# A change to a kernel

A Trainium2 kernel in raw Bass. Each change is traced through the code before it is run; then its result is given, and at the end why.

## The inputs

The reference program's inputs, by name, type and shape:

~~~text
dense_ctx: float32 [512, 16]
ids: int32 [512, 39]
tbl_0: float32 [125000, 16]
tbl_1: float32 [125000, 16]
tbl_2: float32 [125000, 16]
tbl_3: float32 [12500, 16]
tbl_4: float32 [12500, 16]
tbl_5: float32 [12500, 16]
tbl_6: float32 [125000, 16]
tbl_7: float32 [12500, 16]
tbl_8: float32 [125000, 16]
tbl_9: float32 [12500, 16]
tbl_10: float32 [1250, 16]
tbl_11: float32 [12500, 16]
tbl_12: float32 [125000, 16]
tbl_13: float32 [1000, 16]
tbl_14: float32 [12500, 16]
tbl_15: float32 [125000, 16]
tbl_16: float32 [12500, 16]
tbl_17: float32 [125000, 16]
tbl_18: float32 [125000, 16]
tbl_19: float32 [125000, 16]
tbl_20: float32 [125000, 16]
tbl_21: float32 [125000, 16]
tbl_22: float32 [125000, 16]
tbl_23: float32 [125000, 16]
tbl_24: float32 [1250, 16]
tbl_25: float32 [1000, 16]
tbl_26: float32 [1250, 16]
tbl_27: float32 [1000, 16]
tbl_28: float32 [1000, 16]
tbl_29: float32 [12500, 16]
tbl_30: float32 [12500, 16]
tbl_31: float32 [1000, 16]
tbl_32: float32 [1000, 16]
tbl_33: float32 [1000, 16]
tbl_34: float32 [1250, 16]
tbl_35: float32 [1000, 16]
tbl_36: float32 [1000, 16]
tbl_37: float32 [1000, 16]
tbl_38: float32 [12500, 16]
W_top1: float32 [400, 512]
b_top1: float32 [512]
W_top2: float32 [512, 256]
b_top2: float32 [256]
W_top3: float32 [256, 1]
L0_rec_W0: float32 [128, 1521]
L0_rec_b0: float32 [128]
L0_rec_W1: float32 [128, 4992]
L0_rec_b1: float32 [128]
L0_rec_W2: float32 [128, 4992]
L0_rec_b2: float32 [128]
~~~

## The kernel

This version passes the check below.

~~~python
from contextlib import ExitStack
import concourse.bass as bass
from concourse import mybir
B, F, D, H = 512, 39, 16, 128
P = 128
COLS = 512
TILES_PER_GROUP = COLS // P
GROUPS = B * D // COLS
TILES = GROUPS * TILES_PER_GROUP
GB = COLS // D
TB = P // D
QUARTERS = B // P
FD = F * D
J1 = F + 1
SHIFTS = F // 2 + 1
PER_BLOCK = P // F
BLOCKS = -(-SHIFTS // PER_BLOCK)
ROWS = [F * min(PER_BLOCK, SHIFTS - PER_BLOCK * b) for b in range(BLOCKS)]
PAIRS = PER_BLOCK * F
LO = 64
STACK = LO + F
UNITS = COLS // H
CHUNKS = -(-F // UNITS)
WIDTH = [min(UNITS, F - UNITS * c) for c in range(CHUNKS)]
T_BANKS = 5
ACT_CHUNKS = [0, 1, 3, 4, 6, 7, 9]
DVE_CHUNKS = [c for c in range(CHUNKS) if c not in ACT_CHUNKS]
NA, ND = len(ACT_CHUNKS), len(DVE_CHUNKS)
RED = 4
HR = H // RED
X0_COPIES = 5
W2_SLOT = 5
W2_LOADS = -(-F // W2_SLOT)
W2_SLOTS = 3
PIECES = [(0, 2), (2, 3), (3, 4)]
TOP1, TOP2 = 512, 256
M1, M2 = TOP1 // P, TOP2 // P
SEL_AT = [8 + 3 * b for b in range(BLOCKS)]
PAIR_AT = [11 + 3 * b for b in range(BLOCKS)]
def tower_program(nc, ids, tables, dense_t, pair_a, pair_b, w1, w2, b0, b1, b2,
                  top1, top_b1, top2, top_b2, top3, select, consts, out):
    f32, f32r, i32 = mybir.dt.float32, mybir.dt.float32r, mybir.dt.int32
    ALU = mybir.AluOpType
    ACT = mybir.ActivationFunctionType
    AX = mybir.AxisListType
    ctx = ExitStack()
    with ctx:
        def sb(name, shape, dt=f32):
            return ctx.enter_context(nc.sbuf_tensor(name, shape, dt))
        def pb(name, shape):
            return ctx.enter_context(nc.psum_tensor(name, shape, f32))
        def sem(name):
            return ctx.enter_context(nc.semaphore(name))
        idx = sb("idx", [P, QUARTERS * F], i32)
        emb = sb("emb", [P, 2, FD])
        emb_dram = nc.dram_tensor("emb_scratch", (B, FD), f32, kind="Internal").ap()
        rep = sb("rep", [PAIRS, COLS])
        raw = sb("raw", [STACK, COLS])
        stack = sb("stack", [STACK, COLS], f32r)
        x0t = sb("x0t", [P, TILES_PER_GROUP, J1])
        diag = sb("diag", [P, 2, TB, J1])
        pairs = sb("pairs", [PAIRS, 2, COLS])
        x1 = sb("x1", [P, COLS])
        x1_hi = sb("x1_hi", [P, COLS], f32r)
        x1_lo = sb("x1_lo", [P, COLS], f32r)
        prod = sb("prod", [P, 2, J1, H])
        x2 = sb("x2", [P, 2, H])
        G = sb("G", [P, J1, B])
        w1_hi = sb("w1_hi", [P, F * H], f32r)
        w1_lo = sb("w1_lo", [P, F * H], f32r)
        w2_ring = sb("w2_ring", [P, W2_SLOTS, W2_SLOT * H])
        w_pair = sb("w_pair", [PAIRS, BLOCKS, H])
        sel = sb("sel", [STACK, BLOCKS * PAIRS + J1], f32r)
        mask = sb("mask", [P, TB])
        z0 = sb("z0", [P, B])
        z2 = sb("z2", [P, B])
        dense = sb("dense", [D, B])
        bias = sb("bias", [P, 2 + M1 + M2])
        bias16 = sb("bias16", [P, 1])
        w3 = sb("w3", [P, M2])
        y = sb("y", [1, B])
        flat_g = G[:, :, :].rearrange("p j b -> p (j b)")
        w1_raw = flat_g[:, 0:F * H]
        at = F * H
        pair_a_raw = flat_g[0:PAIRS, at:at + BLOCKS * H]
        at += BLOCKS * H
        pair_b_raw = flat_g[0:PAIRS, at:at + BLOCKS * H]
        at += BLOCKS * H
        sel_raw = flat_g[0:STACK, at:at + BLOCKS * PAIRS + J1]
        flat_p = prod[:, :, :, :].rearrange("p a j h -> p (a j h)")
        wt1 = flat_p[:, 0:4 * TOP1].rearrange("p (c n) -> p c n", c=4)
        wt2 = flat_p[:, 4 * TOP1:4 * TOP1 + M1 * TOP2].rearrange("p (c n) -> p c n", c=M1)
        at = 4 * TOP1 + M1 * TOP2
        h1 = flat_p[:, at:at + M1 * B].rearrange("p (c n) -> p c n", c=M1)
        at += M1 * B
        h2 = flat_p[:, at:at + M2 * B].rearrange("p (c n) -> p c n", c=M2)
        t_bank = [pb(f"t_bank{i}", [P, COLS]) for i in range(T_BANKS)]
        sel_bank = pb("sel_bank", [P, COLS])
        x1_bank = pb("x1_bank", [P, COLS])
        small_bank = pb("small_bank", [P, COLS])
        g_psum = small_bank[:, 0:TB * J1].rearrange("p (b j) -> p b j", b=TB)
        x0t_psum = small_bank[:, TB * J1:TB * J1 + J1]
        ids_loaded = sem("ids_loaded")
        w_loaded = sem("w_loaded")
        small_loaded = sem("small_loaded")
        raw_zeroed = sem("raw_zeroed")
        ones_set = sem("ones_set")
        bias16_ready = sem("bias16_ready")
        gathered = [sem(f"gathered{q}") for q in range(QUARTERS)]
        emb_stored = [sem(f"emb_stored{q}") for q in range(QUARTERS)]
        w_split_hi = sem("w_split_hi")
        w_split_lo = sem("w_split_lo")
        sel_ready = sem("sel_ready")
        wpair_ready = sem("wpair_ready")
        x0_loaded = sem("x0_loaded")
        stack_hi = sem("stack_hi")
        stack_lo = sem("stack_lo")
        x0t_mm = sem("x0t_mm")
        x0t_ready = sem("x0t_ready")
        sel_mm = sem("sel_mm")
        pair_ready = sem("pair_ready")
        pair_mm = sem("pair_mm")
        x1_ready = sem("x1_ready")
        x1_hi_ready = sem("x1_hi_ready")
        x1_lo_ready = sem("x1_lo_ready")
        z0_ready = sem("z0_ready")
        t_mm = sem("t_mm")
        act_scaled = sem("act_scaled")
        dve_scaled = sem("dve_scaled")
        summed = sem("summed")
        diag_ready = sem("diag_ready")
        g_mm = sem("g_mm")
        g_copied = sem("g_copied")
        w2_loaded = [sem(f"w2_loaded{i}") for i in range(W2_SLOTS)]
        w2_used = sem("w2_used")
        z2_ready = sem("z2_ready")
        top_loaded = sem("top_loaded")
        top_mm = sem("top_mm")
        h_ready = sem("h_ready")
        y_ready = sem("y_ready")
        y_stored = sem("y_stored")
        block = ctx.enter_context(nc.Block())
        def scaled_before(t, c):
            tile, chunk = (t, c - T_BANKS) if c >= T_BANKS else (t - 1, c - T_BANKS + CHUNKS)
            if chunk in ACT_CHUNKS:
                return act_scaled, tile * NA + (ACT_CHUNKS.index(chunk) + 1)
            return dve_scaled, tile * ND + (DVE_CHUNKS.index(chunk) + 1)
        @block.sync
        def _(sp):
            sp.dma_start(idx[:, :].rearrange("p (q f) -> p q f", q=QUARTERS),
                         ids.rearrange("(q p) f -> p q f", p=P)).then_inc(ids_loaded, 16)
            sp.dma_start(sel_raw, select).then_inc(w_loaded, 16)
            sp.dma_start(pair_a_raw, pair_a).then_inc(w_loaded, 16)
            sp.dma_start(pair_b_raw, pair_b).then_inc(w_loaded, 16)
            sp.dma_start(w1_raw, w1).then_inc(w_loaded, 16)
            for slot in range(2):
                sp.dma_start(prod[:, slot, F, :], b1.to_broadcast([P, H])).then_inc(small_loaded, 16)
            sp.dma_start(mask[:, :], consts).then_inc(small_loaded, 16)
            sp.dma_start(bias[:, 0:1], b0).then_inc(small_loaded, 16)
            sp.dma_start(bias[:, 1:2], b2).then_inc(small_loaded, 16)
            sp.dma_start(bias[:, 2:2 + M1], top_b1).then_inc(small_loaded, 16)
            sp.dma_start(bias[:, 2 + M1:], top_b2).then_inc(small_loaded, 16)
            sp.dma_start(w3[:, :], top3).then_inc(small_loaded, 16)
            sp.dma_start(dense[:, :], dense_t).then_inc(small_loaded, 16)
            for i in range(W2_SLOTS):
                sp.dma_start(w2_ring[:, i, :], w2[:, i * W2_SLOT * H:(i + 1) * W2_SLOT * H]).then_inc(w2_loaded[i], 16)
            sp.wait_ge(raw_zeroed, 1)
            def load_x0(g):
                src = emb_dram[bass.ds(g * GB, GB), :].rearrange("b (f d) -> f b d", d=D)
                for dst, row in ((rep, 0), (rep, F), (rep, 2 * F), (raw, 0), (raw, LO)):
                    sp.dma_start(dst[row:row + F, :].rearrange("f (b d) -> f b d", d=D), src).then_inc(x0_loaded, 16)
            for q in range(QUARTERS):
                sp.wait_ge(emb_stored[q], 16)
                if q == 0:
                    load_x0(0)
                with sp.Fori(max(q * GROUPS // QUARTERS, 1), (q + 1) * GROUPS // QUARTERS) as g:
                    sp.wait_ge(pair_ready, g * BLOCKS)
                    sp.wait_ge(stack_lo, g)
                    load_x0(g)
            sp.wait_ge(summed, TILES * RED)
            for c in range(3):
                sp.dma_start(wt1[:, c, :], top1[c * P:(c + 1) * P, :]).then_inc(top_loaded, 16)
            sp.dma_start(wt1[0:D, 3, :], top1[3 * P:3 * P + D, :]).then_inc(top_loaded, 16)
            sp.dma_start(wt2, top2.rearrange("(c p) n -> p c n", p=P)).then_inc(top_loaded, 16)
            for i in range(W2_SLOTS, W2_LOADS):
                n = min(W2_SLOT, F - i * W2_SLOT)
                sp.wait_ge(w2_used, i - W2_SLOTS + 1)
                sp.dma_start(w2_ring[:, i % W2_SLOTS, 0:n * H],
                             w2[:, i * W2_SLOT * H:(i * W2_SLOT + n) * H]).then_inc(w2_loaded[i % W2_SLOTS], 16)
            sp.wait_ge(y_ready, 1)
            sp.dma_start(out.rearrange("b o -> o b"), y[:, :]).then_inc(y_stored, 16)
            sp.wait_ge(y_stored, 16)
        @block.gpsimd
        def _(pool):
            pool.memset(raw[:, :], 0.0).then_inc(raw_zeroed, 1)
            pool.memset(x0t[:, :, :], 1.0).then_inc(ones_set, 1)
            pool.wait_ge(ids_loaded, 16)
            def gather(q, f):
                if q >= 2 and f == 0:
                    pool.wait_ge(emb_stored[q - 2], 16)
                pool.indirect_dma_start(
                    out=emb[:, q % 2, f * D:(f + 1) * D], out_offset=None, in_=tables[f],
                    in_offset=bass.IndirectOffsetOnAxis(ap=idx[:, q * F + f:q * F + f + 1], axis=0),
                ).then_inc(gathered[q], 16)
            def store(q):
                pool.wait_ge(gathered[q], 16 * F)
                pool.dma_start(emb_dram[q * P:(q + 1) * P, :], emb[:, q % 2, :]).then_inc(emb_stored[q], 16)
            def diagonal(t, slot, first):
                pool.wait_ge(x0t_ready, t + 1)
                if not first:
                    pool.wait_ge(g_mm, t - 1)
                pool.tensor_tensor(
                    diag[:, slot % 2, :, :],
                    x0t[:, slot:slot + 1, :].to_broadcast([P, TB, J1]),
                    mask[:, :].unsqueeze(2).to_broadcast([P, TB, J1]), ALU.mult).then_inc(diag_ready, 1)
            for f in range(F):
                gather(0, f)
            store(0)
            pool.wait_ge(small_loaded, 16 * 9)
            per_quarter = TILES // QUARTERS
            share = -(-F // (per_quarter - 1))
            for q in range(QUARTERS - 1):
                for i in range(per_quarter):
                    for f in range(i * share, min((i + 1) * share, F)):
                        gather(q + 1, f)
                    if i * share < F <= (i + 1) * share:
                        store(q + 1)
                    t = q * per_quarter + i
                    diagonal(t, t % TILES_PER_GROUP, t < 2)
            with pool.Fori(GROUPS - GROUPS // QUARTERS, GROUPS) as g:
                for s in range(TILES_PER_GROUP):
                    diagonal(g * TILES_PER_GROUP + s, s, False)
        @block.tensor
        def _(pe):
            def select_pairs(g, b):
                if b == 0:
                    pe.wait_ge(stack_lo, g + 1)
                if not (b == 0 and isinstance(g, int) and g == 0):
                    pe.wait_ge(pair_ready, g * BLOCKS + b)
                pe.matmul(sel_bank[0:ROWS[b], :], sel[:, b * PAIRS:b * PAIRS + ROWS[b]], stack[:, :],
                          start=True, stop=True).then_inc(sel_mm, 1)
            def pair_product(g, b):
                pe.wait_ge(pair_ready, g * BLOCKS + (b + 1))
                if b == 0 and not (isinstance(g, int) and g == 0):
                    pe.wait_ge(x1_ready, g)
                pe.matmul(x1_bank[:, :], w_pair[0:ROWS[b], b, :], pairs[0:ROWS[b], b % 2, :],
                          start=b == 0, stop=b == BLOCKS - 1).then_inc(pair_mm, 1)
            def transpose_x0(g, s, copied=None):
                if s == 0:
                    pe.wait_ge(stack_lo, g + 1)
                if not (s == 0 and isinstance(g, int) and g == 0):
                    pe.wait_ge(x0t_ready, g * TILES_PER_GROUP + s)
                if copied is not None:
                    pe.wait_ge(g_copied, copied)
                pe.matmul(x0t_psum, stack[:, s * P:(s + 1) * P], sel[:, BLOCKS * PAIRS:],
                          start=True, stop=True).then_inc(x0t_mm, 1)
            def g_product(t, slot, transposed):
                pe.wait_ge(summed, (t + 1) * RED)
                pe.wait_ge(diag_ready, t + 1)
                pe.wait_ge(x0t_ready, transposed)
                if not (isinstance(t, int) and t == 0):
                    pe.wait_ge(g_copied, t)
                pe.matmul(small_bank[:, 0:TB * J1], x2[:, slot % 2, :],
                          diag[:, slot % 2, :, :].rearrange("p b j -> p (b j)"),
                          start=True, stop=True).then_inc(g_mm, 1)
            def t_chunk(t, s, c, first_tile):
                if not (first_tile and c < T_BANKS):
                    pe.wait_ge(*scaled_before(t, c))
                cols = slice(c * COLS, c * COLS + WIDTH[c] * H)
                acc = t_bank[c % T_BANKS][:, 0:WIDTH[c] * H]
                hi, lo = x1_hi[:, s * P:(s + 1) * P], x1_lo[:, s * P:(s + 1) * P]
                pe.matmul(acc, hi, w1_hi[:, cols], start=True, stop=False)
                pe.matmul(acc, hi, w1_lo[:, cols], start=False, stop=False)
                pe.matmul(acc, lo, w1_hi[:, cols], start=False, stop=True).then_inc(t_mm, 1)
            def group(g, first=False, last=False):
                for s in range(TILES_PER_GROUP):
                    t = g * TILES_PER_GROUP + s
                    piece = 0 if s < 2 else s - 1
                    pe.wait_ge(x1_lo_ready, g * len(PIECES) + (piece + 1))
                    for c in range(CHUNKS):
                        p = s * CHUNKS + c
                        t_chunk(t, s, c, first and s == 0)
                        if p == 2:
                            transpose_x0(g, TILES_PER_GROUP - 1, None if first else t - 2)
                        if c == 5 and not (first and s < 2):
                            ahead = 0 if last else max(s - 1, 0)
                            g_product(t - 2, s, (g + 1) * TILES_PER_GROUP + ahead)
                        if not last:
                            if c == 8 and s > 0:
                                transpose_x0(g + 1, s - 1, None if first and s < 2 else t - 1)
                            if p in SEL_AT:
                                select_pairs(g + 1, SEL_AT.index(p))
                            if p in PAIR_AT:
                                pair_product(g + 1, PAIR_AT.index(p))
            pe.wait_ge(sel_ready, 1)
            pe.wait_ge(wpair_ready, 1)
            for b in range(BLOCKS):
                select_pairs(0, b)
                if b < TILES_PER_GROUP - 1:
                    transpose_x0(0, b)
                if b > 0:
                    pair_product(0, b - 1)
            pair_product(0, BLOCKS - 1)
            pe.wait_ge(w_split_lo, 1)
            group(0, first=True)
            with pe.Fori(1, GROUPS - 1) as g:
                group(g)
            group(GROUPS - 1, last=True)
            g_product(TILES - 2, 0, TILES)
            g_product(TILES - 1, 1, TILES)
            pe.wait_ge(g_copied, TILES)
            for j in range(F):
                i, k = j // W2_SLOT, j % W2_SLOT
                if k == 0:
                    pe.wait_ge(w2_loaded[i % W2_SLOTS], 16 * (i // W2_SLOTS + 1))
                mm = pe.matmul(t_bank[0][:, :], w2_ring[:, i % W2_SLOTS, k * H:(k + 1) * H], G[:, j, :],
                               start=j == 0, stop=j == F - 1)
                if k == W2_SLOT - 1 or j == F - 1:
                    mm.then_inc(w2_used, 1)
            pe.wait_ge(top_loaded, 16 * 5)
            pe.wait_ge(z0_ready, GROUPS)
            feats = [z0[:, :], G[:, F, :], dense[:, :], z2[:, :]]
            weights = [(0, P), (1, P), (3, D), (2, P)]
            for m in range(M1):
                for n in range(3):
                    w, k = weights[n]
                    pe.matmul(t_bank[1 + m][:, :], wt1[0:k, w, m * P:(m + 1) * P], feats[n],
                              start=n == 0, stop=False)
            pe.wait_ge(z2_ready, 1)
            for m in range(M1):
                pe.matmul(t_bank[1 + m][:, :], wt1[:, 2, m * P:(m + 1) * P], feats[3],
                          start=False, stop=True).then_inc(top_mm, 1)
            for m in range(M2):
                for c in range(M1):
                    pe.wait_ge(h_ready, c + 1)
                    mm = pe.matmul((sel_bank, x1_bank)[m][:, :], wt2[:, c, m * P:(m + 1) * P], h1[:, c, :],
                                   start=c == 0, stop=c == M1 - 1)
                mm.then_inc(top_mm, 1)
            for m in range(M2):
                pe.wait_ge(h_ready, M1 + m + 1)
                mm = pe.matmul(small_bank[0:1, :], w3[:, m:m + 1], h2[:, m, :], start=m == 0, stop=m == M2 - 1)
            mm.then_inc(top_mm, 1)
        @block.scalar
        def _(act):
            def copy_x0t(g, s, first):
                t = g * TILES_PER_GROUP + s
                act.wait_ge(x0t_mm, t + 1)
                if not first:
                    prev = t - TILES_PER_GROUP
                    act.wait_ge(act_scaled, (prev + 1) * NA)
                    act.wait_ge(dve_scaled, (prev + 1) * ND)
                    act.wait_ge(diag_ready, prev + 1)
                act.activation(x0t[:, s, 0:F], x0t_psum[:, 0:F], ACT.Copy).then_inc(x0t_ready, 1)
            def split_x0_hi(g, first):
                act.wait_ge(x0_loaded, (g + 1) * (16 * X0_COPIES))
                if not first:
                    act.wait_ge(x0t_mm, g * TILES_PER_GROUP)
                    act.wait_ge(sel_mm, g * BLOCKS)
                act.activation(stack[:, :], raw[:, :], ACT.Copy).then_inc(stack_hi, 1)
            def bias_x1(g, first):
                act.wait_ge(pair_mm, (g + 1) * BLOCKS)
                if not first:
                    act.wait_ge(x1_lo_ready, g * len(PIECES))
                    act.wait_ge(z0_ready, g)
                act.activation(x1[:, :], x1_bank[:, :], ACT.Identity, bias=bias[:, 0:1]).then_inc(x1_ready, 1)
            def split_x1_hi(g, i, first):
                a, b = PIECES[i]
                act.wait_ge(x1_ready, g + 1)
                if not first:
                    act.wait_ge(t_mm, (g - 1) * (TILES_PER_GROUP * CHUNKS) + b * CHUNKS)
                act.activation(x1_hi[:, a * P:b * P], x1[:, a * P:b * P], ACT.Copy).then_inc(x1_hi_ready, 1)
            def copy_g(t, g, s):
                act.wait_ge(g_mm, t + 1)
                act.activation(G[:, :, bass.ds(g * GB + s * TB, TB)].rearrange("p j b -> p b j"),
                               g_psum, ACT.Copy).then_inc(g_copied, 1)
            def scale_chunk(t, s, c, first):
                act.wait_ge(t_mm, t * CHUNKS + (c + 1))
                if c == ACT_CHUNKS[0]:
                    act.wait_ge(x0t_ready, t + 1)
                    if not (first and s < 2):
                        act.wait_ge(summed, (t - 1) * RED)
                for u in range(WIDTH[c]):
                    j = c * UNITS + u
                    last = act.activation(prod[:, s % 2, j, :], t_bank[c % T_BANKS][:, u * H:(u + 1) * H],
                                          ACT.Copy, scale=x0t[:, s, j:j + 1])
                last.then_inc(act_scaled, 1)
            def group(g, first=False, last=False):
                for s in range(TILES_PER_GROUP):
                    t = g * TILES_PER_GROUP + s
                    for c in ACT_CHUNKS:
                        scale_chunk(t, s, c, first)
                        if s == 0 and c == 0:
                            split_x1_hi(g, 2, first)
                        if s == 0 and c == 3:
                            copy_x0t(g, TILES_PER_GROUP - 1, first)
                        if c == 6 and not (first and s < 2):
                            copy_g(t - 2, g if s >= 2 else g - 1, (s - 2) % TILES_PER_GROUP)
                        if not last:
                            if s == 0 and c == 4:
                                split_x0_hi(g + 1, False)
                            if s > 0 and c == 9:
                                copy_x0t(g + 1, s - 1, False)
                            if s == 3 and c == 0:
                                bias_x1(g + 1, False)
                                split_x1_hi(g + 1, 0, False)
                            if s == 3 and c == 1:
                                split_x1_hi(g + 1, 1, False)
            act.wait_ge(w_loaded, 16 * 4)
            act.activation(sel[:, :], sel_raw, ACT.Copy).then_inc(sel_ready, 1)
            act.activation(w1_hi[:, :], w1_raw, ACT.Copy).then_inc(w_split_hi, 1)
            act.wait_ge(ones_set, 1)
            act.wait_ge(small_loaded, 16 * 9)
            split_x0_hi(0, True)
            for s in range(TILES_PER_GROUP - 1):
                copy_x0t(0, s, True)
            bias_x1(0, True)
            split_x1_hi(0, 0, True)
            split_x1_hi(0, 1, True)
            group(0, first=True)
            with act.Fori(1, GROUPS - 1) as g:
                group(g)
            group(GROUPS - 1, last=True)
            copy_g(TILES - 2, GROUPS - 1, 2)
            copy_g(TILES - 1, GROUPS - 1, 3)
            act.wait_ge(bias16_ready, 1)
            act.wait_ge(w2_used, W2_LOADS)
            act.activation(z2[:, :], t_bank[0][:, :], ACT.Identity, bias=bias16[:, 0:1]).then_inc(z2_ready, 1)
            for m in range(M1):
                act.wait_ge(top_mm, m + 1)
                act.activation(h1[:, m, :], t_bank[1 + m][:, :], ACT.Relu, bias=bias[:, 2 + m:3 + m]).then_inc(h_ready, 1)
            for m in range(M2):
                act.wait_ge(top_mm, M1 + m + 1)
                act.activation(h2[:, m, :], (sel_bank, x1_bank)[m][:, :], ACT.Relu,
                               bias=bias[:, 2 + M1 + m:3 + M1 + m]).then_inc(h_ready, 1)
            act.wait_ge(top_mm, M1 + M2 + 1)
            act.activation(y[:, :], small_bank[0:1, :], ACT.Copy).then_inc(y_ready, 1)
        @block.vector
        def _(dve):
            def split_x0_lo(g):
                dve.wait_ge(stack_hi, g + 1)
                dve.tensor_tensor(stack[LO:STACK, :], raw[LO:STACK, :], stack[LO:STACK, :],
                                  ALU.subtract).then_inc(stack_lo, 1)
            def form_pairs(g, b, first):
                dve.wait_ge(sel_mm, g * BLOCKS + (b + 1))
                if not (first and b < 2):
                    dve.wait_ge(pair_mm, g * BLOCKS + max(b - 1, 0))
                dve.tensor_tensor(pairs[0:ROWS[b], b % 2, :], sel_bank[0:ROWS[b], :], rep[0:ROWS[b], :],
                                  ALU.mult).then_inc(pair_ready, 1)
            def split_x1_lo(g, i):
                a, b = PIECES[i]
                dve.wait_ge(x1_hi_ready, g * len(PIECES) + (i + 1))
                dve.tensor_tensor(x1_lo[:, a * P:b * P], x1[:, a * P:b * P], x1_hi[:, a * P:b * P],
                                  ALU.subtract).then_inc(x1_lo_ready, 1)
            def sum_z0(g):
                dve.wait_ge(x1_ready, g + 1)
                dve.tensor_reduce(z0[:, bass.ds(g * GB, GB)],
                                  x1[:, :].rearrange("p (b d) -> p b d", d=D), AX.X, ALU.add)\
                   .then_inc(z0_ready, 1)
            def scale_chunk(t, s, c, first):
                dve.wait_ge(t_mm, t * CHUNKS + (c + 1))
                if c == DVE_CHUNKS[0]:
                    dve.wait_ge(x0t_ready, t + 1)
                    if not (first and s < 2):
                        dve.wait_ge(summed, (t - 1) * RED)
                j, n = c * UNITS, WIDTH[c]
                dve.tensor_tensor(prod[:, s % 2, j:j + n, :],
                                  t_bank[c % T_BANKS][:, 0:n * H].rearrange("p (j h) -> p j h", h=H),
                                  x0t[:, s, j:j + n].unsqueeze(2).to_broadcast([P, n, H]),
                                  ALU.mult).then_inc(dve_scaled, 1)
            def sum_over_j(t, slot, i, first):
                if i == 0:
                    dve.wait_ge(act_scaled, (t + 1) * NA)
                    dve.wait_ge(dve_scaled, (t + 1) * ND)
                    if not first:
                        dve.wait_ge(g_mm, t - 1)
                h = slice(i * HR, (i + 1) * HR)
                dve.tensor_reduce(x2[:, slot % 2, h], prod[:, slot % 2, :, h].rearrange("p j h -> p h j"),
                                  AX.X, ALU.add).then_inc(summed, 1)
            def group(g, first=False, last=False):
                for s in range(TILES_PER_GROUP):
                    t = g * TILES_PER_GROUP + s
                    for c in range(CHUNKS):
                        p = s * CHUNKS + c
                        if c in DVE_CHUNKS:
                            scale_chunk(t, s, c, first)
                        if not last:
                            if p in SEL_AT:
                                form_pairs(g + 1, SEL_AT.index(p), False)
                            if p == 5:
                                split_x0_lo(g + 1)
                            if p == 32:
                                split_x1_lo(g + 1, 0)
                            if p == 33:
                                split_x1_lo(g + 1, 1)
                            if p == 35:
                                sum_z0(g + 1)
                        if p == 2:
                            split_x1_lo(g, 2)
                        if c in (3, 5, 6, 8) and not (first and s == 0):
                            sum_over_j(t - 1, s + 1, (3, 5, 6, 8).index(c), first and s < 3)
            dve.wait_ge(w_loaded, 16 * 4)
            dve.tensor_tensor(w_pair[:, :, :].rearrange("p c h -> p (c h)"), pair_a_raw, pair_b_raw,
                              ALU.add).then_inc(wpair_ready, 1)
            dve.wait_ge(w_split_hi, 1)
            dve.tensor_tensor(w1_lo[:, :], w1_raw, w1_hi[:, :], ALU.subtract).then_inc(w_split_lo, 1)
            dve.wait_ge(small_loaded, 16 * 9)
            dve.tensor_scalar(bias16[:, :], bias[:, 1:2], float(D), None, ALU.mult).then_inc(bias16_ready, 1)
            split_x0_lo(0)
            for b in range(BLOCKS):
                form_pairs(0, b, True)
            split_x1_lo(0, 0)
            split_x1_lo(0, 1)
            sum_z0(0)
            group(0, first=True)
            with dve.Fori(1, GROUPS - 1) as g:
                group(g)
            group(GROUPS - 1, last=True)
            for i in range(RED):
                sum_over_j(TILES - 1, 1, i, False)
def kernel(**inputs):
    import numpy as np
    import concourse.bacc as _bacc
    from concourse.bass_utils import run_bass_kernel_spmd as _run
    w0 = np.asarray(inputs["L0_rec_W0"]).reshape(H, F, F)
    zero = np.zeros((F, H), w0.dtype)
    def shifted(w, first):
        wide = np.concatenate([w, w], axis=1).reshape(F * 2 * F, H)
        rows = [wide[s:s + (F - 1) * (2 * F + 1) + 1:2 * F + 1] for s in range(SHIFTS)]
        if not first:
            rows[0] = zero
        rows += [zero] * (BLOCKS * PER_BLOCK - SHIFTS)
        return np.ascontiguousarray(np.stack(rows).reshape(BLOCKS, PAIRS, H).transpose(1, 0, 2)).reshape(PAIRS, BLOCKS * H)
    def by_k(w):
        return np.ascontiguousarray(np.asarray(w).reshape(H, F, H).transpose(2, 1, 0)).reshape(H, F * H)
    select = np.zeros((STACK, BLOCKS * PAIRS + J1), np.float32)
    for row in (0, LO):
        for s in range(SHIFTS):
            for j in range(F):
                select[row + (j + s) % F, s * F + j] = 1.0
        for j in range(F):
            select[row + j, BLOCKS * PAIRS + j] = 1.0
    same = np.zeros((P, TB), np.float32)
    for p in range(P):
        same[p, p // D] = 1.0
    arrays = {
        "ids": np.ascontiguousarray(inputs["ids"]),
        "dense_t": np.ascontiguousarray(np.asarray(inputs["dense_ctx"]).T),
        "pair_a": shifted(w0.transpose(1, 2, 0), True),
        "pair_b": shifted(w0.transpose(2, 1, 0), False),
        "w1": by_k(inputs["L0_rec_W1"]),
        "w2": by_k(inputs["L0_rec_W2"]),
        "b0": np.asarray(inputs["L0_rec_b0"]).reshape(H, 1),
        "b1": np.asarray(inputs["L0_rec_b1"]).reshape(1, H),
        "b2": np.asarray(inputs["L0_rec_b2"]).reshape(H, 1),
        "top1": np.ascontiguousarray(inputs["W_top1"]),
        "top_b1": np.ascontiguousarray(np.asarray(inputs["b_top1"]).reshape(M1, P).T),
        "top2": np.ascontiguousarray(inputs["W_top2"]),
        "top_b2": np.ascontiguousarray(np.asarray(inputs["b_top2"]).reshape(M2, P).T),
        "top3": np.ascontiguousarray(np.asarray(inputs["W_top3"]).reshape(M2, P).T),
        "select": select,
        "consts": same,
    }
    for f in range(F):
        arrays[f"tbl_{f}"] = np.ascontiguousarray(inputs[f"tbl_{f}"])
    nc = _bacc.Bacc("TRN2", target_bir_lowering=False, num_devices=1)
    aps = {n: nc.dram_tensor(f"in_{n}", a.shape, mybir.dt.from_np(a.dtype), kind="ExternalInput").ap()
           for n, a in arrays.items()}
    out = nc.dram_tensor("out_y", (B, 1), mybir.dt.float32, kind="ExternalOutput").ap()
    tables = [aps.pop(f"tbl_{f}") for f in range(F)]
    tower_program(nc, tables=tables, out=out, **aps)
    r = _run(nc, [{f"in_{n}": a for n, a in arrays.items()}], core_ids=[0])
    return r.results[0]["out_y"]
~~~

## The check

Each version is built for the chip and then run in the instruction-level simulator with its race detector on. The run must end, and the outputs must be finite and agree with the reference within bounds. A version can fail by a data race, a semaphore race, a deadlock, NaN or inf, wrong values, a read of memory that it has not written, or a refusal by the build. The simulator fills memory that was never written with NaN and refuses most reads of bytes that still belong to an earlier tile.

## Change 1, to the kernel above

~~~diff
--- before.py
+++ after.py
@@ -32,11 +32,13 @@
 W2_SLOT = 5
 W2_LOADS = -(-F // W2_SLOT)
 W2_SLOTS = 3
-PIECES = [(0, 2), (2, 3), (3, 4)]
+PIECES = [(0, 3), (3, 4)]
+FOLD = 8
 TOP1, TOP2 = 512, 256
 M1, M2 = TOP1 // P, TOP2 // P
-SEL_AT = [8 + 3 * b for b in range(BLOCKS)]
-PAIR_AT = [11 + 3 * b for b in range(BLOCKS)]
+SEL_AT = [6 + 4 * b for b in range(BLOCKS)]
+PAIR_AT = [9 + 4 * b for b in range(BLOCKS)]
+SUM_AT = (3, 4, 6, 7)
 def tower_program(nc, ids, tables, dense_t, pair_a, pair_b, w1, w2, b0, b1, b2,
                   top1, top_b1, top2, top_b2, top3, select, consts, out):
     f32, f32r, i32 = mybir.dt.float32, mybir.dt.float32r, mybir.dt.int32
@@ -99,7 +101,7 @@
         x1_bank = pb("x1_bank", [P, COLS])
         small_bank = pb("small_bank", [P, COLS])
         g_psum = small_bank[:, 0:TB * J1].rearrange("p (b j) -> p b j", b=TB)
-        x0t_psum = small_bank[:, TB * J1:TB * J1 + J1]
+        x0t_psum = t_bank[(CHUNKS - 1) % T_BANKS][:, WIDTH[-1] * H:WIDTH[-1] * H + J1]
         ids_loaded = sem("ids_loaded")
         w_loaded = sem("w_loaded")
         small_loaded = sem("small_loaded")
@@ -128,6 +130,7 @@
         act_scaled = sem("act_scaled")
         dve_scaled = sem("dve_scaled")
         summed = sem("summed")
+        folded = sem("folded")
         diag_ready = sem("diag_ready")
         g_mm = sem("g_mm")
         g_copied = sem("g_copied")
@@ -213,6 +216,12 @@
                     diag[:, slot % 2, :, :],
                     x0t[:, slot:slot + 1, :].to_broadcast([P, TB, J1]),
                     mask[:, :].unsqueeze(2).to_broadcast([P, TB, J1]), ALU.mult).then_inc(diag_ready, 1)
+            def fold(t, slot):
+                ends = 2 * FOLD // UNITS
+                pool.wait_ge(act_scaled, t * NA + sum(c < ends for c in ACT_CHUNKS))
+                pool.wait_ge(dve_scaled, t * ND + sum(c < ends for c in DVE_CHUNKS))
+                pool.tensor_tensor(prod[:, slot % 2, FOLD:2 * FOLD, :], prod[:, slot % 2, FOLD:2 * FOLD, :],
+                                   prod[:, slot % 2, 0:FOLD, :], ALU.add).then_inc(folded, 1)
             for f in range(F):
                 gather(0, f)
             store(0)
@@ -227,9 +236,11 @@
                         store(q + 1)
                     t = q * per_quarter + i
                     diagonal(t, t % TILES_PER_GROUP, t < 2)
+                    fold(t, t)
             with pool.Fori(GROUPS - GROUPS // QUARTERS, GROUPS) as g:
                 for s in range(TILES_PER_GROUP):
                     diagonal(g * TILES_PER_GROUP + s, s, False)
+                    fold(g * TILES_PER_GROUP + s, s)
         @block.tensor
         def _(pe):
             def select_pairs(g, b):
@@ -245,27 +256,24 @@
                     pe.wait_ge(x1_ready, g)
                 pe.matmul(x1_bank[:, :], w_pair[0:ROWS[b], b, :], pairs[0:ROWS[b], b % 2, :],
                           start=b == 0, stop=b == BLOCKS - 1).then_inc(pair_mm, 1)
-            def transpose_x0(g, s, copied=None):
-                if s == 0:
-                    pe.wait_ge(stack_lo, g + 1)
-                if not (s == 0 and isinstance(g, int) and g == 0):
-                    pe.wait_ge(x0t_ready, g * TILES_PER_GROUP + s)
-                if copied is not None:
-                    pe.wait_ge(g_copied, copied)
+            def transpose_x0(s):
                 pe.matmul(x0t_psum, stack[:, s * P:(s + 1) * P], sel[:, BLOCKS * PAIRS:],
                           start=True, stop=True).then_inc(x0t_mm, 1)
-            def g_product(t, slot, transposed):
+            def g_product(t, slot):
                 pe.wait_ge(summed, (t + 1) * RED)
                 pe.wait_ge(diag_ready, t + 1)
-                pe.wait_ge(x0t_ready, transposed)
                 if not (isinstance(t, int) and t == 0):
                     pe.wait_ge(g_copied, t)
                 pe.matmul(small_bank[:, 0:TB * J1], x2[:, slot % 2, :],
                           diag[:, slot % 2, :, :].rearrange("p b j -> p (b j)"),
                           start=True, stop=True).then_inc(g_mm, 1)
-            def t_chunk(t, s, c, first_tile):
+            def t_chunk(t, s, c, first_tile, last):
                 if not (first_tile and c < T_BANKS):
                     pe.wait_ge(*scaled_before(t, c))
+                if c == CHUNKS - 1 - T_BANKS:
+                    pe.wait_ge(x0t_ready, TILES if last else t + TILES_PER_GROUP)
+                if c == CHUNKS - 1 and not last:
+                    transpose_x0(s)
                 cols = slice(c * COLS, c * COLS + WIDTH[c] * H)
                 acc = t_bank[c % T_BANKS][:, 0:WIDTH[c] * H]
                 hi, lo = x1_hi[:, s * P:(s + 1) * P], x1_lo[:, s * P:(s + 1) * P]
@@ -275,19 +283,13 @@
             def group(g, first=False, last=False):
                 for s in range(TILES_PER_GROUP):
                     t = g * TILES_PER_GROUP + s
-                    piece = 0 if s < 2 else s - 1
-                    pe.wait_ge(x1_lo_ready, g * len(PIECES) + (piece + 1))
+                    pe.wait_ge(x1_lo_ready, g * len(PIECES) + (1 if s < 3 else 2))
                     for c in range(CHUNKS):
                         p = s * CHUNKS + c
-                        t_chunk(t, s, c, first and s == 0)
-                        if p == 2:
-                            transpose_x0(g, TILES_PER_GROUP - 1, None if first else t - 2)
+                        t_chunk(t, s, c, first and s == 0, last)
                         if c == 5 and not (first and s < 2):
-                            ahead = 0 if last else max(s - 1, 0)
-                            g_product(t - 2, s, (g + 1) * TILES_PER_GROUP + ahead)
+                            g_product(t - 2, s)
                         if not last:
-                            if c == 8 and s > 0:
-                                transpose_x0(g + 1, s - 1, None if first and s < 2 else t - 1)
                             if p in SEL_AT:
                                 select_pairs(g + 1, SEL_AT.index(p))
                             if p in PAIR_AT:
@@ -296,8 +298,10 @@
             pe.wait_ge(wpair_ready, 1)
             for b in range(BLOCKS):
                 select_pairs(0, b)
-                if b < TILES_PER_GROUP - 1:
-                    transpose_x0(0, b)
+                if b < TILES_PER_GROUP:
+                    if b > 0:
+                        pe.wait_ge(x0t_ready, b)
+                    transpose_x0(b)
                 if b > 0:
                     pair_product(0, b - 1)
             pair_product(0, BLOCKS - 1)
@@ -306,8 +310,8 @@
             with pe.Fori(1, GROUPS - 1) as g:
                 group(g)
             group(GROUPS - 1, last=True)
-            g_product(TILES - 2, 0, TILES)
-            g_product(TILES - 1, 1, TILES)
+            g_product(TILES - 2, 0)
+            g_product(TILES - 1, 1)
             pe.wait_ge(g_copied, TILES)
             for j in range(F):
                 i, k = j // W2_SLOT, j % W2_SLOT
@@ -390,32 +394,30 @@
                     for c in ACT_CHUNKS:
                         scale_chunk(t, s, c, first)
                         if s == 0 and c == 0:
-                            split_x1_hi(g, 2, first)
-                        if s == 0 and c == 3:
-                            copy_x0t(g, TILES_PER_GROUP - 1, first)
+                            split_x1_hi(g, 1, first)
+                        if c == 1:
+                            if s > 0 and not last:
+                                copy_x0t(g + 1, s - 1, False)
+                            if s == 0 and not first:
+                                copy_x0t(g, TILES_PER_GROUP - 1, False)
                         if c == 6 and not (first and s < 2):
                             copy_g(t - 2, g if s >= 2 else g - 1, (s - 2) % TILES_PER_GROUP)
                         if not last:
-                            if s == 0 and c == 4:
+                            if s == 0 and c == 1:
                                 split_x0_hi(g + 1, False)
-                            if s > 0 and c == 9:
-                                copy_x0t(g + 1, s - 1, False)
-                            if s == 3 and c == 0:
+                            if s == 3 and c == 4:
                                 bias_x1(g + 1, False)
                                 split_x1_hi(g + 1, 0, False)
-                            if s == 3 and c == 1:
-                                split_x1_hi(g + 1, 1, False)
             act.wait_ge(w_loaded, 16 * 4)
             act.activation(sel[:, :], sel_raw, ACT.Copy).then_inc(sel_ready, 1)
             act.activation(w1_hi[:, :], w1_raw, ACT.Copy).then_inc(w_split_hi, 1)
             act.wait_ge(ones_set, 1)
             act.wait_ge(small_loaded, 16 * 9)
             split_x0_hi(0, True)
-            for s in range(TILES_PER_GROUP - 1):
+            for s in range(TILES_PER_GROUP):
                 copy_x0t(0, s, True)
             bias_x1(0, True)
             split_x1_hi(0, 0, True)
-            split_x1_hi(0, 1, True)
             group(0, first=True)
             with act.Fori(1, GROUPS - 1) as g:
                 group(g)
@@ -471,10 +473,11 @@
                 if i == 0:
                     dve.wait_ge(act_scaled, (t + 1) * NA)
                     dve.wait_ge(dve_scaled, (t + 1) * ND)
+                    dve.wait_ge(folded, t + 1)
                     if not first:
                         dve.wait_ge(g_mm, t - 1)
                 h = slice(i * HR, (i + 1) * HR)
-                dve.tensor_reduce(x2[:, slot % 2, h], prod[:, slot % 2, :, h].rearrange("p j h -> p h j"),
+                dve.tensor_reduce(x2[:, slot % 2, h], prod[:, slot % 2, FOLD:, h].rearrange("p j h -> p h j"),
                                   AX.X, ALU.add).then_inc(summed, 1)
             def group(g, first=False, last=False):
                 for s in range(TILES_PER_GROUP):
@@ -486,18 +489,16 @@
                         if not last:
                             if p in SEL_AT:
                                 form_pairs(g + 1, SEL_AT.index(p), False)
-                            if p == 5:
+                            if p == 2:
                                 split_x0_lo(g + 1)
-                            if p == 32:
+                            if p == 37:
                                 split_x1_lo(g + 1, 0)
-                            if p == 33:
-                                split_x1_lo(g + 1, 1)
-                            if p == 35:
+                            if p == 39:
                                 sum_z0(g + 1)
                         if p == 2:
-                            split_x1_lo(g, 2)
-                        if c in (3, 5, 6, 8) and not (first and s == 0):
-                            sum_over_j(t - 1, s + 1, (3, 5, 6, 8).index(c), first and s < 3)
+                            split_x1_lo(g, 1)
+                        if c in SUM_AT and not (first and s == 0):
+                            sum_over_j(t - 1, s + 1, SUM_AT.index(c), first and s < 3)
             dve.wait_ge(w_loaded, 16 * 4)
             dve.tensor_tensor(w_pair[:, :, :].rearrange("p c h -> p (c h)"), pair_a_raw, pair_b_raw,
                               ALU.add).then_inc(wpair_ready, 1)
@@ -509,7 +510,6 @@
             for b in range(BLOCKS):
                 form_pairs(0, b, True)
             split_x1_lo(0, 0)
-            split_x1_lo(0, 1)
             sum_z0(0)
             group(0, first=True)
             with dve.Fori(1, GROUPS - 1) as g:
~~~

### Trace

**Step 1. The hunks.**
- Constants: `PIECES` has two entries, `FOLD = 8`, `SEL_AT` = 6,10,…,30, `PAIR_AT` = 9,13,…,33, `SUM_AT = (3,4,6,7)`.
- `x0t_psum` moves from `small_bank` to `t_bank[4][:, 384:424]`.
- New semaphore `folded`; new Pool `fold` on `prod`, called after each `diagonal`.
- `transpose_x0` loses its waits and runs inside `t_chunk` at c = 9; `t_chunk` gains an `x0t_ready` wait at c = 4.
- `g_product` loses its `x0t_ready` wait.
- PE's `x1_lo_ready` targets change.
- The PE prologue makes four transposes.
- Scalar: `copy_x0t` moves to c = 1, `split_x0_hi` to c = 1, `bias_x1` and piece 0 to s = 3, c = 4.
- Vector: the sum covers j = 8..39 and waits on `folded`; the splits and `sum_z0` move.

Derived values: TILES = 64, GROUPS = 16, BLOCKS = 7, CHUNKS = 10, NA = 7, ND = 3.

**Step 2. Does `x0t_psum` overlap chunk 9 or 4?** `WIDTH[-1]` is 3, so chunk 9 writes columns 0:384 of bank 4 and the transpose writes 384:424, under 512. Chunk 4 writes all 512. Chunk 9's `start=True` comes after the transpose and clears the whole bank's bits. The Trainium skill's PSUM page states that only bits are cleared and that unwritten bytes keep data readable by ScalarE. The transpose is a complete group (`stop=True`) and nothing accumulates onto it, so its values survive.

**Step 3. Can ACT read bank 4 while PE writes it?** The same page makes any such overlap in a bank and quadrant an error. In tile t the transpose for index t+4 precedes chunk 9. ACT copies it in tile t+1 at c = 1, after `scale_chunk` waited `t_mm >= (t+1)*10 + 2`, hence after chunk 9 of tile t completed.
- PE's next write there is chunk 4 of tile t+1. It waits for `x0t_ready`: at tile t the target is t+4, and the latest transpose made in tile t-1 has index t+3, whose copy brings the count to t+4.
- Tile 0: target 4, met by four prologue copies. Tile 20: target 24, from `copy_x0t(5, 3)` at s = 0. Tile 60: target 64, from `copy_x0t(15, 3)`, present because `not first` holds even in the last group.
- In the prologue, transpose b waits `x0t_ready >= b`.
- Before the chunk 9 transpose, `scaled_before(t, 9)` has waited for ACT's chunk 4. The vector chunks 2, 5, 8 use banks 2, 0, 3.

Both directions are held by waits.

**Step 4. Is `stack` ready without the removed `stack_lo` wait?** The first transpose for g+1 is at p = 9. `select_pairs(g + 1, 0)` at p = 6, on the same queue, waits `stack_lo >= g+2`. In the prologue `select_pairs(0, 0)` precedes it. For the overwrite, `split_x0_hi(g+1)` waits `x0t_mm >= 4(g+1)` and `sel_mm >= 7(g+1)`, exactly all readers of group g's data.

**Step 5. `small_bank` after the removed waits.** Only the g product writes it in the main loop. `pe.wait_ge(g_copied, t)` guards it against the scalar read, and `copy_g` waits `g_mm >= t+1`. With `x0t_psum` gone, the dropped `x0t_ready` protected nothing else.

**Step 6. `x0t` overwrite.** `copy_x0t(g+1, s-1)` at tile t replaces the slot of tile t-1. It waits `act_scaled >= 7t`, `dve_scaled >= 3t`, `diag_ready >= t`: all readers of tile t-1. At s = 0, `copy_x0t(g, 3)` has prev = 4g-1 and the same numbers.

Can the `diag_ready` wait close a loop? `diagonal(t-1)` needs `g_mm >= t-2`, produced by PE at tile t-1, c = 5, and follows `fold(t-2)`, which needs only tile t-2's first chunks. All lie before tile t's c = 1.

**Step 7. `fold` arithmetic and ordering.** `ends` is 4, so it needs chunks 0..3, that is j = 0..15. Waits are `act_scaled >= 7t+3` (chunks 0, 1, 3) and `dve_scaled >= 3t+1` (chunk 2). It adds rows 0..7 into 8..15; the sum over 8..39 then holds all 40 terms, b1 in row 39 included.
- Operands are fp32 SBUF of shape [128, 8, 128], output exactly equal to one input: legal on GpSimd, with no PSUM. Each element and its sources share a partition.
- Tile t+2's writes wait `summed >= (t+1)*4`; `sum_over_j(t)` waited `folded >= t+1`, so the fold has finished reading.
- Concurrent writes by ACT and DVE in tile t are at j >= 16.
- Slots: `fold(t, t)` for 0..47, then s in the loop for 48..63; 4g is even, so parity agrees. The final count 64 meets the last sum's wait.
- The later load of `wt1` waits `summed >= 256`, past every fold.

**Step 8. Does `fold` delay a store into a deadlock?** `share` is 3, so `store(1)` comes at i = 12, after `fold(11)`. ACT needs group 4's load at tile 12, c = 1. `fold(11)` needs only tile 11 chunks, and `diagonal(11)` needs `g_mm >= 10`, from tile 11 at c = 5. Both precede tile 12's wait. The next quarters repeat it at tiles 28 and 44. SP's load also needs `pair_ready >= 28` and `stack_lo >= 4`, finished in group 2 and so earlier. No cycle.

**Step 9. New pair schedule.** DVE forms block b at p = 6+4b, needing PE's select at the same p and `pair_mm` through block b-2, issued at p = 4b+1. PE's product b at 9+4b needs the form at 6+4b. The last product is p = 33. `split_x0_lo` at p = 2 waits on ACT's c = 1, while PE at p = 6 waits on that result. The sums at c = 3, 4, 6, 7 concern t-1; PE's c = 5 product concerns t-2, already summed in tile t-1. All dependencies point backward.

**Step 10. Two x1 pieces.** `bias_x1(g+1)` at p = 34 needs product 6 (p = 33), `x1_lo_ready >= 2(g+1)` from p = 2, and `z0_ready >= g+1` from the previous group's p = 39. Piece 0 then waits `t_mm >= 40g+30`, so tiles 0..2 are finished with columns 0:384. Piece 1 in group g+1 waits `t_mm >= 40(g+1)`. DVE's lo splits at p = 37 and p = 2 inherit these through `x1_hi_ready`. PE uses target 2g+1 for s < 3 and 2g+2 for s = 3: matching increments. The prologue supplies count 1 and p = 2 supplies count 2.

**Step 11. Tail.** The top layers reuse banks 1..4 after `g_copied >= 64`; ACT's last copies follow its chunk 9 reads of tile 63, and DVE's reads finished before the sum.

**Step 12. Weighing.** No fault was found. The riskiest access is the scalar read of `x0t_psum` in a bank shared with chunks 4 and 9. The chunk 1 `t_mm` wait closes it on one side, and `pe.wait_ge(x0t_ready, TILES if last else t + TILES_PER_GROUP)` on the other. The forecast is that the version will pass.

Verdict before the run: it passes the check (chance of passing: 88 in 100).

### Result

The version passed the check.

## Why change 1 passed

A near version failed with a data race:

~~~text
PsumBankConflict: PSUM bank conflict (core 0): Activation READ(t_bank4) and the earlier PE WRITE(t_bank4) both use PSUM bank 4, partitions 0-31, and nothing orders them: the earlier instruction is PE instruction #2161 and engine Activation is only synchronized with PE instructions through #2152.
Prior Instruction I-1674 :  PE Matmult out=[dt.float32@t_bank4_set:[[512, 128], [1, 512]]] in=[dt.float32r@w1_hi_set+2048:[[4992, 128], [1, 512]], dt.float32r@x1_lo_set:[[512, 128], [1, 128]]] start_tensor_calc=False stop_tensor_calc=True tile_size=(128, 128) tile_position=(0, 0)  update:S[t_mm]++1
[cut]
~~~

From that version to this one:

~~~diff
--- before.py
+++ after.py
@@ -271,6 +271,6 @@
                 if not (first_tile and c < T_BANKS):
                     pe.wait_ge(*scaled_before(t, c))
-                if c == CHUNKS - 1 - T_BANKS and not first_tile:
-                    pe.wait_ge(x0t_ready, t + (TILES_PER_GROUP - 1) + (0 if last else 1))
+                if c == CHUNKS - 1 - T_BANKS:
+                    pe.wait_ge(x0t_ready, TILES if last else t + TILES_PER_GROUP)
                 if c == CHUNKS - 1 and not last:
                     transpose_x0(s)
~~~

The transposed x0 sits in columns 384:424 of `t_bank[4]`. Chunk 4 overwrites that bank, so PE must not start chunk 4 before the last scalar copy of the transpose is done. In the code `pe.wait_ge(x0t_ready, TILES if last else t + TILES_PER_GROUP)` enforces this. The target at tile 60 is 64, which is the count that `copy_x0t(15, 3)` produces in that tile at c = 1.

The near version asked for `t + (TILES_PER_GROUP - 1)` in the last group, which is 63 at tile 60 and already met before that copy. Recounting the PE matmuls gives 18 + 140 + 14 × 142 = 2146 before tile 60. The third matmul of its chunk 4 is therefore #2161, and chunk 1 ends at #2152, the printed limit of Activation's knowledge. The 512-wide `w1_hi_set+2048` operand fits chunk 4, and `x1_lo_set` without an offset fits s = 0. The message cuts off the name of the Activation read, but with knowledge that ends at chunk 1 of tile 60 it can only be `copy_x0t(15, 3)`: the scalar reads of chunks 4 and 9 in that bank wait for later `t_mm` counts.

The rule that two engines need an order on one bank and quadrant comes from the message and from the Trainium skill's PSUM page. The old expression also asks for 65 and 66 at tiles 62 and 63, while only 64 copies exist; that is a hang on paper, not run.

The trace in hindsight. The forecast was right. Step 3 decided it: it found the shared bank, held both directions by waits, and recounted the target of 64 at tile 60 from `copy_x0t(15, 3)`, exactly where the near version broke. The pass supports the waits of steps 6 to 10 in the simulator: the fold, the pair schedule and the two x1 pieces brought no race or deadlock there. Behaviour on a chip is not run.

To carry over. When a scratch output moves into a PSUM bank that other matmuls reuse, check that the writer's wait equals the reader's completed count in the first, middle and last groups, and that no target exceeds the total number of increments.
